# PSUM bank plan of the first pass: column transposes alternating over two banks, and mirror transposes moved to the column-sum bank in groups of three blocks

A Trainium2 kernel in raw Bass, reviewed for correctness before it was run.

## The reference

~~~python
import numpy as np
import jax
import jax.numpy as jnp
def _softmax(x, axis=-1):
    return jax.nn.softmax(x, axis=axis)
def _gelu(x):
    return jax.nn.gelu(x, approximate=True)
def _silu(x):
    return jax.nn.silu(x)
def _sigmoid(x):
    return jax.nn.sigmoid(x)
def _layernorm(x, axis=-1, eps=1e-05):
    m = jnp.mean(x, axis=axis, keepdims=True)
    v = jnp.var(x, axis=axis, keepdims=True)
    return (x - m) / jnp.sqrt(v + eps)
def _scatter_add(tgt, idx, src, axis=0):
    return tgt.at[idx].add(src)
def _segment_sum(src, seg, n):
    return jax.ops.segment_sum(src, seg, n)
kernel_name = 'mk_adj_resnorm_d1_adj_r2_fb550d'
def setup_inputs(seed: int=0):
    np.random.seed(seed)
    _w = jnp.asarray
    def _rec_inputs():
        import jax
        import jax.numpy as jnp
        _gk = jax.random.key(seed)
        x = 7.22e-05 + 1 * jax.random.normal(jax.random.fold_in(_gk, 1), (2048, 512), jnp.float32)
        _w = (1.0 + jnp.arange(2048, dtype=jnp.float32)) ** (-0.5)
        _w = _w / _w.mean()
        _pij = jnp.clip(0.000976562 * _w[:, None] * _w[None, :], 0.0, 1.0)
        _a = jax.random.uniform(jax.random.fold_in(_gk, 2), (2048, 2048)) < _pij
        _a = jnp.logical_or(_a, jnp.swapaxes(_a, -1, -2))
        _a = jnp.logical_or(_a, jnp.eye(2048, dtype=bool))
        _af = _a.astype(jnp.float32)
        _d = jnp.maximum(_af.sum(-1), 1.0) ** (-0.5)
        _af = _af * _d[..., :, None] * _d[..., None, :]
        adj = _af
        return (x, adj)
    x, adj = _rec_inputs()
    def _L0_gnn_setup():
        import jax, jax.numpy as jnp
        import numpy as np
        N = 4096
        D = 512
        def adjacent_mat(adj):
            adj = adj + jnp.eye(adj.shape[0], dtype=adj.dtype)
            deg = jnp.sum(adj, axis=1)
            dinv = jnp.where(deg > 0, deg ** (-0.5), 0.0).astype(adj.dtype)
            return dinv[:, None] * adj * dinv[None, :]
        key = jax.random.key(seed)
        k1, k2 = jax.random.split(key)
        x = jax.random.normal(k1, (N, D), dtype=jnp.float32)
        Coefficient2 = 1e-08 * jnp.ones((N, N), dtype=jnp.float32)
        A = jax.random.uniform(k2, (N, N), dtype=jnp.float32)
        return {'x': x, 'Coefficient2': Coefficient2, 'A': A}
    _L0_gnn_all = _L0_gnn_setup()
    _L0_gnn_in = {k: v for k, v in _L0_gnn_all.items() if k in ()}
    del _L0_gnn_all
    return {'x': x, 'adj': adj}
def reference(x, adj):
    import jax
    import jax.numpy as jnp
    def _L0_gnn_ref(x, Coefficient2, A):
        import jax, jax.numpy as jnp
        import numpy as np
        N = 4096
        D = 512
        def adjacent_mat(adj):
            adj = adj + jnp.eye(adj.shape[0], dtype=adj.dtype)
            deg = jnp.sum(adj, axis=1)
            dinv = jnp.where(deg > 0, deg ** (-0.5), 0.0).astype(adj.dtype)
            return dinv[:, None] * adj * dinv[None, :]
        A_c = jax.lax.stop_gradient(A)
        adj = adjacent_mat((A_c + A_c.T) * 0.5)
        y = Coefficient2 @ adj
        y = y @ x
        return y
    x = _layernorm(x + _L0_gnn_ref(x, adj, adj), axis=-1)
    return x
_drawn_inputs = setup_inputs
def setup_inputs(seed=0):
    import zlib
    import numpy as np
    out = dict(_drawn_inputs(seed))
    spreads = {}
    factors = {}
    for name, (base, spread) in spreads.items():
        noise = np.random.default_rng([zlib.crc32(name.encode()), seed]).standard_normal(out[name].shape)
        drawn = base * np.exp(spread * noise) if base else spread * noise
        out[name] = jnp.asarray(drawn.astype(out[name].dtype))
    for name, factor in factors.items():
        out[name] = (out[name] * factor).astype(out[name].dtype)
    return out
~~~

## The kernel before

This version passed the check below.

~~~python
def build(nc, x, adj, out):
    from contextlib import ExitStack
    import concourse.bass as bass
    from concourse import mybir
    F32, F32R = mybir.dt.float32, mybir.dt.float32r
    ALU = mybir.AluOpType
    ACT = mybir.ActivationFunctionType
    AXIS = mybir.AxisListType
    P = 128
    N, D = x.shape
    NB = N // P
    G = 4
    NR = NB - G
    CB = 4
    NC = NB // CB
    S = 32
    NS = P // S
    SLOTS = 6
    KEPT = 4
    HALVED = 5
    FIRST_LOW = [5, 6, 8]
    F = 4
    PANEL = NB * P * F
    LOT = G * P * F
    EPS = 1e-5
    TINY = 1e-30
    REST = [3, 2, 1] + list(range(NR - 1, G - 1, -1))
    MADE = list(range(NR, NB)) + [0] + REST
    GROUPS = [3, 0, 2, 1]
    a_rows = adj.rearrange("(b p) (n c) -> b p n c", p=P, c=P)
    a_cols = adj.rearrange("(k p) (m c) -> m p k c", p=P, c=P)
    a_strips = adj.rearrange("(m q u) (g s c) -> m s q u g c", u=NS, q=S, s=NS, c=P)
    x_rows = x.rearrange("(b p) d -> b p d", p=P)
    out_rows = out.rearrange("(b p) d -> b p d", p=P)
    ctx = ExitStack()
    with ctx:
        place = [1152]
        def at(name, shape, dt, offset):
            return nc.alloc_sbuf_tensor_at(name, shape, dt, offset=offset)
        def room(size):
            offset = place[0]
            place[0] += -(-size // 32) * 32
            return offset
        def sb(name, shape, dt):
            size = F
            for n in shape[1:]:
                size *= n
            return at(name, shape, dt, room(size))
        def sem(name):
            return ctx.enter_context(nc.semaphore(name))
        u_hi = sb("u_hi", [P, NB, D], F32R)
        u_lo_at = room(NB * D * F)
        u_lo = at("u_lo", [P, NB, D], F32R, u_lo_at)
        u_x = at("u_x", [P, NB, D], F32, u_lo_at)
        store_at = room((NR - 1) * PANEL)
        store = at("store", [P, NB, NR - 1, P], F32, store_at)
        store_lo = at("store_lo", [P, NB, NR - 1, P], F32R, store_at)
        w_hi_at = room(2 * PANEL)
        w_hi = at("w_hi", [P, 2, NB, P], F32R, w_hi_at)
        early_at = place[0]
        col_slots = [sb(f"col_slot{j}", [P, NB - 2 - j, P], F32) for j in range(3)]
        c0_at = room(PANEL)
        c0 = at("c0", [P, NB, P], F32, c0_at)
        c0_lo = at("c0_lo", [P, NB, P], F32R, c0_at)
        col_acc = sb("col_acc", [P, NB - 1, P], F32)
        lots_at = room(KEPT * 2 * LOT)
        lots_s, lots_r = [[at(f"lots_{name}{j}", [P, n, 2, G, P], dt, where) for j, (n, where) in
                           enumerate(((KEPT, lots_at), (SLOTS - KEPT, w_hi_at + PANEL)))]
                          for name, dt in (("s", F32), ("r", F32R))]
        w_next = at("w_next", [P, NB, P], F32R, early_at)
        x_res = at("x_res", [P, 2, D], F32, early_at)
        y_out = at("y_out", [P, 2, D], F32, early_at + 2 * D * F)
        z3_at = early_at + PANEL
        z0_at = z3_at + 2 * CB * D * F
        z_raw_at = z0_at + 2 * CB * D * F
        z_raw = at("z_raw", [P, 2, 2, D], F32R, z_raw_at)
        assert z_raw_at + 2 * 2 * D * F <= place[0]
        def panel(p, of=store):
            return of[:, :, p - 1]
        z_early = {g: at(f"z{g}", [P, 2, CB, D], F32R, where) for g, where in ((3, z3_at), (0, z0_at))}
        z_panels = {2: 2, 1: 10}
        strips = [panel(p).rearrange("p (u g) c -> p u g c", u=NS) for p in (1, 9)]
        turned = [panel(p) for p in (8, 7)]
        w2_lo = [panel(p, store_lo) for p in (6, 5)]
        def z_tile(g, h, t):
            if g in z_early:
                return z_early[g][:, h, t]
            k, p = 4 * t + 2 * h, z_panels[g]
            return store_lo[:, k:k + 2, p - 1:p + 1].rearrange("p k m c -> p k (m c)")
        def z_strip(g, part, t):
            if g in z_early:
                return z_early[g][part:part + S, :, t]
            p = z_panels[g]
            return store_lo[part:part + S, 4 * t:4 * t + 4, p - 1:p + 1].rearrange("p k m c -> p k (m c)")
        ident = sb("ident", [P, P], F32)
        ident2 = sb("ident2", [P, P], F32)
        ones = sb("ones", [P, 1], F32)
        mhalf = sb("mhalf", [P, 1], F32)
        part_sum = sb("part_sum", [P, NB, 5], F32)
        row_sum = sb("row_sum", [P, NB], F32)
        deg = sb("deg", [P, NB], F32)
        deg_pos = sb("deg_pos", [P, NB], F32)
        deg_safe = sb("deg_safe", [P, NB], F32)
        deg_pow = sb("deg_pow", [P, NB], F32)
        dinv = sb("dinv", [P, NB], F32)
        dinv_half = sb("dinv_half", [P, NB], F32)
        stats = sb("stats", [P, 2, 6], F32)
        mean_var = sb("mean_var", [P, 2, 2], F32)
        var_eps = sb("var_eps", [P, 2], F32)
        rstd = sb("rstd", [P, 2], F32)
        ps = ctx.enter_context(nc.psum_tensor("ps", [P, 8, CB * P], F32))
        acc_last = [ps[:, m] for m in range(G)]
        acc_first = ps[:, G]
        idle = ps[:, G + 1, 0:P]
        csum = ps[:, G + 1]
        tp = [ps[:, n].rearrange("p (b c) -> p b c", c=P) for n in (G + 2, G + 3)]
        parked = [ps[:, m].rearrange("p (b c) -> p b c", c=P) for m in range(G)]
        acc_rest = [ps[:, G + 3], csum, ps[:, G + 2], ps[:, 0]]
        acc2 = [ps[:, 1], ps[:, 2]]
        s_const = sem("constants_made")
        s_ident = sem("ident_made")
        s_in = [sem(f"step_loaded{k}") for k in range(NB)]
        s_half = [sem(f"step_half_loaded{k}") for k in range(1, HALVED)]
        s_tail = [sem(f"row_tail_loaded{k}") for k in range(1, HALVED)]
        s_in0 = [sem(f"step0_part_loaded{h}") for h in range(3)]
        s_tm0 = sem("row0_mirrored_in_psum")
        s_x = [sem(f"x_loaded{k}") for k in range(NB)]
        s_tc = sem("cols_transposed")
        s_add = sem("row_chunk_added")
        s_c0 = sem("col0_chunk_stored")
        s_d0 = sem("col0_diag_added")
        s_diag = sem("store_diag_added")
        s_diagl = sem("lot_diag_added")
        s_tm = sem("row_mirrored_in_psum")
        s_mir = sem("mirror_stored")
        s_mhi = sem("corner_hi_ready")
        s_mlo = sem("corner_lo_ready")
        s_near = sem("next_col_acc_made")
        s_ca = sem("last_col_acc_made")
        s_cb = sem("col_acc_made")
        s_ones = sem("col_sum_in_psum")
        s_rsum = sem("row_summed")
        s_deg = sem("deg_made")
        s_safe = sem("deg_safe_made")
        s_pos = sem("deg_pos_made")
        s_pow = sem("deg_pow_made")
        s_dinv = sem("dinv_made")
        s_dhalf = sem("dinv_half_made")
        s_uh = sem("u_hi_ready")
        s_ul = sem("u_lo_ready")
        s_whi = sem("lot_hi_ready")
        s_wlo = sem("lot_lo_ready")
        s_p0hi = sem("panel0_hi_ready")
        s_p0lo = sem("panel0_lo_ready")
        s_prod = sem("step_multiplied")
        s_hi = sem("rest_hi_ready")
        s_lo = sem("rest_lo_ready")
        s_mm = sem("rest_panel_done")
        s_zh = sem("z_hi_ready")
        s_zl = sem("z_lo_ready")
        s_zstrip = [sem(f"z_in_strips{j}") for j in range(2)]
        s_row2 = [sem(f"strips_loaded{j}") for j in range(2)]
        s_at = sem("strips_turned")
        s_hi2 = sem("hi2_ready")
        s_lo2 = sem("lo2_ready")
        s_mm2 = sem("panel2_done")
        s_xres = [sem(f"xres_loaded{j}") for j in range(2)]
        s_res = sem("residual_added")
        s_stat = sem("stats_made")
        s_var = sem("var_made")
        s_veps = sem("var_eps_made")
        s_rstd = sem("rstd_made")
        s_y = sem("y_normalised")
        s_out = [sem(f"out_stored{j}") for j in range(2)]
        block = ctx.enter_context(nc.Block())
        def slot_of(k):
            return KEPT + k if k < SLOTS - KEPT else k % KEPT
        def lot(k, lots, part):
            j = slot_of(k)
            return lots[0][:, j, part] if j < KEPT else lots[1][:, j - KEPT, part]
        def lot_sum(k):
            return lot(k, lots_s, 0)
        def lot_lo(k):
            return lot(k, lots_r, 0)
        def lot_hi(k):
            return lot(k, lots_r, 1)
        def row(k, b0, b1):
            if b1 == 1:
                return c0[:, 0:1]
            if b0 >= NR:
                return lot_sum(k)[:, b0 - NR:b1 - NR]
            return store[:, k, b0 - 1:b1 - 1]
        def col(k, b0, b1):
            return c0[:, b0:b1] if k == 0 else col_slots[(k - 1) % 3][:, b0 - k - 1:b1 - k - 1]
        def chunks_of(k):
            if k == 0:
                return [(0, 1), (1, 5), (5, 9), (9, NR), (NR, NB)]
            return [(b, min(b + CB, NR)) for b in range(k, NR, CB)] + [(max(k, NR), NB)]
        def chunk_at(k):
            return sum(len(chunks_of(j)) for j in range(k))
        def mirrors_of(k):
            parts = [(i, max(b0, k + 1), b1) for i, (b0, b1) in enumerate(chunks_of(k)) if b1 > k + 1]
            return parts[-1:] + parts[:-1]
        def mirror_at(k):
            return sum(len(mirrors_of(j)) for j in range(1, min(k, NR)))
        MIRRORS = mirror_at(NR)
        FIRST = chunks_of(0)[1:]
        FIRST = [(0, FIRST[0][1])] + FIRST[1:]
        def first_group(k):
            return next(n for n, (b0, b1) in enumerate(FIRST) if b0 <= k < b1)
        def near_chunk(k):
            return chunk_at(k) + next(i for i, (b0, b1) in enumerate(chunks_of(k)) if b0 <= k + 1 < b1) + 1
        def last_part(k):
            return (max(k + 2, NR), NB) if k + 2 < NB else None
        def main_part(k):
            return (k + 2, NR) if k + 2 < NR else None
        def last_parts(k):
            return sum(last_part(j) is not None for j in range(k))
        def main_parts(k):
            return sum(main_part(j) is not None for j in range(k))
        def done_by(k):
            if k < 2 or k >= NR:
                return (G + 1) * max(k, 0)
            return (G + 1) * k - (1 if k == 2 else 2 if k == 3 else 3 if k < 8 else G + 1)
        def bank_of(k, i):
            return i % 2 if k < 2 else 0
        def hi_of(n):
            return w_next if n == 1 else w_hi[:, (n + 1) % 2 if n == 0 else n % 2]
        def w_hi2(j):
            return w_hi[:, 1 - j]
        def place_of(m):
            return S * (m % CB), m // CB
        def z_before(n):
            return 64 * (n // 2)
        @block.sync
        def _(sp):
            def load_first():
                for h, (b0, b1) in enumerate(((1, 5), (5, NR), (NR, NB))):
                    sp.dma_start(c0[:, b0:b1], a_cols[0, :, b0:b1]).then_inc(s_in0[h], 16)
                    if h == 0:
                        sp.dma_start(c0[:, 0:1], a_rows[0, :, 0:1]).then_inc(s_in0[h], 16)
                    sp.dma_start(row(0, b0, b1), a_rows[0, :, b0:b1]).then_inc(s_in0[h], 16)
                sp.dma_start(u_x[:, 0], x_rows[0]).then_inc(s_x[0], 16)
            def load_step(k):
                early = s_half[k - 1] if k < HALVED else s_in[k]
                if k < HALVED:
                    sp.dma_start(row(k, k, k + CB), a_rows[k, :, k:k + CB]).then_inc(early, 16)
                elif k < NR:
                    sp.dma_start(store[:, k, k - 1:NR - 1], a_rows[k, :, k:NR]).then_inc(early, 16)
                if k < NB - 1:
                    if k > 3:
                        sp.wait_ge(s_tc, chunk_at(k - 2))
                    b = k + 2 * CB if k < HALVED else NB
                    sp.dma_start(col(k, k + 1, b), a_cols[k, :, k + 1:b]).then_inc(early, 16)
                    if k < HALVED:
                        sp.dma_start(row(k, k + CB, NR), a_rows[k, :, k + CB:NR]).then_inc(s_tail[k - 1], 16)
                    if b < NB:
                        sp.dma_start(col(k, b, NB), a_cols[k, :, b:NB]).then_inc(s_in[k], 16)
                if k >= SLOTS:
                    sp.wait_ge(s_prod, k - KEPT + 1)
                b = max(k, NR)
                sp.dma_start(lot_sum(k)[:, b - NR:G], a_rows[k, :, b:NB]).then_inc(s_in[k], 16)
                sp.dma_start(u_x[:, k], x_rows[k]).then_inc(s_x[k], 16)
            def z_to_strips(n):
                part, g = place_of(MADE[n])
                sp.wait_ge(s_zl, n + 1)
                for t in (0, 2, 1, 3):
                    sp.dma_start(z_strip(g, part, t).bitcast(F32),
                                 z_raw[S * t:S * t + S, n % 2].bitcast(F32)).then_inc(s_zstrip[n % 2], 16)
            def load_strips(q, j):
                for s in (0, 2, 1, 3):
                    sp.dma_start(strips[j][S * s:S * s + S], a_strips[q, s]).then_inc(s_row2[j], 16)
            load_first()
            for k in range(1, NB):
                load_step(k)
            for n in range(NB):
                z_to_strips(n)
                if n == 7:
                    sp.wait_ge(s_mm, 3)
                    load_strips(0, 0)
                if n == 10:
                    sp.wait_ge(s_mm, 6)
                    load_strips(1, 1)
                if n == 12:
                    for j in range(2):
                        sp.dma_start(x_res[:, j], x_rows[j]).then_inc(s_xres[j], 16)
            def next_panel(q, j):
                sp.wait_ge(s_at, NC * (q + 1))
                load_strips(q + 2, j)
                sp.wait_ge(s_res, q + 1)
                sp.dma_start(x_res[:, j], x_rows[q + 2]).then_inc(s_xres[j], 16)
                store_out(q, j)
            def store_out(q, j):
                sp.wait_ge(s_y, q + 1)
                sp.dma_start(out_rows[q], y_out[:, j]).then_inc(s_out[j], 16)
            with sp.Fori(0, NB // 2 - 1) as i:
                for j in range(2):
                    next_panel(2 * i + j, j)
            for j in range(2):
                store_out(NB - 2 + j, j)
            for j in range(2):
                sp.wait_ge(s_out[j], 16 * (NB // 2))
        @block.gpsimd
        def _(pool):
            nc.gpsimd.memset(ident[:], 0.0).then_inc(s_const, 1)
            nc.gpsimd.memset(ones[:], 1.0).then_inc(s_const, 1)
            nc.gpsimd.memset(ident2[:], 0.0).then_inc(s_const, 1)
            nc.gpsimd.memset(mhalf[:], -0.5).then_inc(s_const, 1)
            pool.wait_ge(s_const, 4)
            for t, v in ((ident, 1.0), (ident2, 2.0)):
                nc.gpsimd.affine_select(out=t[:], in_=t[:], compare_op=ALU.not_equal, fill=v, base=0,
                                        pattern=[[-1, P]], channel_multiplier=1).then_inc(s_ident, 1)
            pool.wait_ge(s_ident, 2)
            def accumulate(k, b0, b1, signal):
                nc.gpsimd.tensor_tensor(col_acc[:, b0 - 1:b1 - 1], col_acc[:, b0 - 1:b1 - 1], row(k, b0, b1),
                                        ALU.add).then_inc(signal, 1)
            def invert_root(k):
                pool.wait_ge(s_safe, k + 1)
                nc.gpsimd.tensor_tensor(deg_pow[:, k:k + 1], deg_safe[:, k:k + 1], mhalf[:],
                                        ALU.pow).then_inc(s_pow, 1)
                pool.wait_ge(s_pow, k + 1)
                pool.wait_ge(s_pos, k + 1)
                nc.gpsimd.tensor_tensor(dinv[:, k:k + 1], deg_pow[:, k:k + 1], deg_pos[:, k:k + 1],
                                        ALU.mult).then_inc(s_dinv, 1)
            for k in range(NB):
                invert_root(k)
                if k >= 1 and main_part(k):
                    pool.wait_ge(s_ul, k + 1)
                    pool.wait_ge(s_wlo, k + 1)
                    accumulate(k, *main_part(k), s_cb)
                if k + 1 < NB - 1:
                    pool.wait_ge(s_add, near_chunk(k + 1))
                    pool.wait_ge(s_ca, last_parts(k + 1))
                    pool.wait_ge(s_cb, main_parts(k + 1))
                    pool.wait_ge(s_near, k + 1)
                    accumulate(k + 1, k + 2, k + 3, s_near)
                if 1 <= k < NR:
                    diag = store[:, k, k - 1]
                    nc.gpsimd.tensor_tensor(diag, diag, ident2[:], ALU.add).then_inc(s_diag, 1)
            def rstd_of(q, j):
                pool.wait_ge(s_veps, q + 1)
                nc.gpsimd.tensor_tensor(rstd[:, j:j + 1], var_eps[:, j:j + 1], mhalf[:], ALU.pow).then_inc(s_rstd, 1)
            with pool.Fori(0, NB // 2) as i:
                for j in range(2):
                    rstd_of(2 * i + j, j)
        @block.tensor
        def _(pe):
            def passes(out_, hi, lo, mov_hi, mov_lo, first, last):
                nc.tensor.matmul(out_, hi, mov_hi, start=first, stop=False)
                nc.tensor.matmul(out_, hi, mov_lo, start=False, stop=False)
                return nc.tensor.matmul(out_, lo, mov_hi, start=False, stop=last)
            def keep_busy(n):
                for _ in range(n):
                    nc.tensor.transpose(idle, ident[:], ident[:])
            def first_step():
                for i, (b0, b1) in enumerate(chunks_of(0)):
                    if i == 2:
                        keep_busy(19)
                    if i in (0, 2, 4):
                        pe.wait_ge(s_in0[i // 2], 48 if i == 0 else 32)
                    if i >= 2:
                        pe.wait_ge(s_add, i - 1)
                    for b in range(b0, b1):
                        last = nc.tensor.transpose(tp[i % 2][:, b - b0], c0[:, b], ident[:])
                    last.then_inc(s_tc, 1)
                    if i >= 2:
                        mirror_first(i - 1)
                mirror_first(NC)
            def mirror_first(i):
                b0, b1 = chunks_of(0)[i]
                pe.wait_ge(s_add, i + 1)
                for b in range(b0, b1):
                    last = nc.tensor.transpose(parked[i - 1][:, b - b0], row(0, b, b + 1)[:, 0], ident[:])
                last.then_inc(s_tm0, 1)
            def transpose_cols(k, i, b0, b1):
                pe.wait_ge(s_add, chunk_at(k) + i - (k == 1 and i > 0))
                if k > NR + 1:
                    pe.wait_ge(s_mlo, k - 1 - NR)
                for b in range(b0, b1):
                    src = row(k, b, b + 1) if b == k else col(k, b, b + 1)
                    last = nc.tensor.transpose(tp[bank_of(k, i)][:, b - b0], src[:, 0], ident[:])
                last.then_inc(s_tc, 1)
            def mirror(k, n, i, b0, b1):
                pe.wait_ge(s_add, chunk_at(k) + i + 1)
                if n:
                    pe.wait_ge(s_mir, n)
                for b in range(b0, b1):
                    last = nc.tensor.transpose(tp[1][:, b - b0], row(k, b, b + 1)[:, 0], ident[:])
                last.then_inc(s_tm, 1)
            def mirror_corner(k):
                pe.wait_ge(s_diagl, k - NR + 1)
                pe.wait_ge(s_add, chunk_at(k + 2))
                for b in range(k + 1, NB):
                    last = nc.tensor.transpose(tp[0][:, b - k - 1], row(k, b, b + 1)[:, 0], ident[:])
                last.then_inc(s_tm, 1)
            def col_sums(k):
                pe.wait_ge(s_near, k)
                pe.wait_ge(s_deg, k)
                nc.tensor.matmul(csum[:, k:k + 1], col_acc[:, k - 1], ones[:], start=True, stop=True).then_inc(s_ones, 1)
            def multiply_unit(k, m):
                if m == 0:
                    pe.wait_ge(s_ul, k + 1)
                    pe.wait_ge(s_wlo, k + 1)
                    if k > NR:
                        pe.wait_ge(s_mlo, k - NR)
                if m < G:
                    if k == 0:
                        pe.wait_ge(s_c0, m + 1)
                    last = passes(acc_last[m], lot_hi(k)[:, m], lot_lo(k)[:, m], u_hi[:, k], u_lo[:, k],
                                  k == 0, k == NB - 1)
                else:
                    pe.wait_ge(s_p0lo, first_group(k) + 1)
                    last = passes(acc_first, w_hi[:, 0, k], c0_lo[:, k], u_hi[:, k], u_lo[:, k],
                                  k == 0, k == NB - 1)
                    last.then_inc(s_prod, 1)
            def multiply_rest(n, tiles):
                p = REST[n]
                for t in tiles:
                    if n == 0 and t == 0:
                        pe.wait_ge(s_mir, MIRRORS)
                    if t % CB == 0:
                        pe.wait_ge(s_lo, NC * n + t // CB + 1)
                    last = passes(acc_rest[n % 4], hi_of(n)[:, t], store_lo[:, t, p - 1], u_hi[:, t], u_lo[:, t],
                                  t == 0, t == NB - 1)
                if t == NB - 1:
                    last.then_inc(s_mm, 1)
            pe.wait_ge(s_ident, 2)
            keep_busy(20)
            first_step()
            keep_busy(20)
            units = [(j, m) for j in range(NB) for m in range(G + 1)]
            for k in range(1, NB):
                cols_left = list(enumerate(chunks_of(k)))
                mirrors_left = [(mirror_at(k - 1) + n, m) for n, m in enumerate(mirrors_of(k - 1))] if 2 <= k <= NR else []
                units_left = units[done_by(k - 1):done_by(k)]
                if k < HALVED:
                    pe.wait_ge(s_half[k - 1], 32)
                else:
                    pe.wait_ge(s_in[k], 16 * ((k < NR) + (k < NB - 1) + 1))
                if k > NR:
                    t = CB * (k - NR - 1)
                    cols_left = []
                    transpose_cols(k, 0, *chunks_of(k)[0])
                    col_sums(k)
                    multiply_rest(0, [t])
                    mirror_corner(k - 1)
                    multiply_rest(0, range(t + 1, t + CB))
                first = k <= NR
                while cols_left or mirrors_left or units_left:
                    if cols_left:
                        i, (b0, b1) = cols_left.pop(0)
                        if k < HALVED and i == 2:
                            pe.wait_ge(s_tail[k - 1], 16)
                            pe.wait_ge(s_in[k], 32)
                        transpose_cols(k, i, b0, b1)
                    if mirrors_left:
                        n, (i, b0, b1) = mirrors_left.pop(0)
                        mirror(k - 1, n, i, b0, b1)
                    if units_left and (units_left[0][0] < k - 1 or k == 1 or not cols_left and not mirrors_left):
                        multiply_unit(*units_left.pop(0))
                    if first:
                        col_sums(k)
                        first = False
            multiply_rest(0, range(CB * (NB - NR - 1), NB - 1))
            for unit in units[done_by(NB - 1):]:
                multiply_unit(*unit)
            multiply_rest(0, range(NB - 1, NB))
            for n in range(1, len(REST)):
                if n == 2:
                    pe.wait_ge(s_mlo, G - 1)
                elif n > 2:
                    pe.wait_ge(s_zl, n + 2 if n > 3 else 1)
                multiply_rest(n, range(NB))
            def multiply2(q, j, ready=lambda i: None):
                for i, g in enumerate(GROUPS):
                    ready(i)
                    pe.wait_ge(s_lo2, NC * q + i + 1)
                    for t in range(CB):
                        last = passes(acc2[j], w_hi2(j)[:, CB * g + t], w2_lo[j][:, CB * g + t],
                                      z_tile(g, 0, t), z_tile(g, 1, t),
                                      i == 0 and t == 0, i == NC - 1 and t == CB - 1)
                last.then_inc(s_mm2, 1)
            def z_ready(i):
                for j in range(2):
                    pe.wait_ge(s_zstrip[j], 128 * (i + 1))
            multiply2(0, 0, z_ready)
            multiply2(1, 1)
            with pe.Fori(1, NB // 2) as i:
                for j in range(2):
                    q = 2 * i + j
                    pe.wait_ge(s_res, q - 1)
                    multiply2(q, j)
        @block.scalar
        def _(act):
            def lot_high(k):
                if k < NR:
                    act.wait_ge(s_add, chunk_at(k + 1))
                else:
                    act.wait_ge(s_diagl, k - NR + 1)
                b = max(k, NR) - NR
                nc.scalar.activation(lot_hi(k)[:, b:G], lot_sum(k)[:, b:G], ACT.Copy).then_inc(s_whi, 1)
            def store_mirrors(k, n0, n1):
                for n, (i, b0, b1) in list(enumerate(mirrors_of(k)))[n0:n1]:
                    act.wait_ge(s_tm, mirror_at(k) + n + 1)
                    nc.scalar.activation(store[:, b0:b1, k - 1], tp[1][:, 0:b1 - b0], ACT.Copy).then_inc(s_mir, 1)
            def corner_high(k):
                act.wait_ge(s_tm, MIRRORS + k - NR + 1)
                act.wait_ge(s_prod, NB - KEPT)
                j = slot_of(k + 1)
                nc.scalar.activation(lots_r[0][:, j:j + NB - 1 - k, 1, k - NR], tp[0][:, 0:NB - 1 - k],
                                     ACT.Copy).then_inc(s_mhi, 1)
            def store_first(n):
                act.wait_ge(s_tm0, n + 1)
                b0, b1 = chunks_of(0)[n + 1]
                nc.scalar.activation(c0[:, b0:b1], parked[n][:, 0:b1 - b0], ACT.Copy).then_inc(s_c0, 1)
            def first_sum(b0, b1, signal):
                nc.scalar.activation(col_acc[:, b0 - 1:b1 - 1], row(0, b0, b1), ACT.Copy).then_inc(signal, 1)
            def first_high(n):
                act.wait_ge(s_c0, n + 1)
                if n == 0:
                    act.wait_ge(s_d0, 1)
                b0, b1 = FIRST[n]
                nc.scalar.activation(w_hi[:, 0, b0:b1], c0[:, b0:b1], ACT.Copy).then_inc(s_p0hi, 1)
            def u_high(k):
                act.wait_ge(s_x[k], 16)
                act.wait_ge(s_dinv, k + 1)
                nc.scalar.activation(u_hi[:, k], u_x[:, k], ACT.Copy, scale=dinv[:, k:k + 1]).then_inc(s_uh, 1)
            def rest_high(n, cs=range(NC)):
                if n == 0:
                    act.wait_ge(s_prod, SLOTS - KEPT)
                elif n == 1:
                    act.wait_ge(s_tc, chunk_at(NB))
                elif n == 2:
                    act.wait_ge(s_prod, NB)
                else:
                    act.wait_ge(s_mm, n - 1 if n > 3 else 1)
                act.wait_ge(s_mir, mirror_at(REST[0] + 1) if n == 0 else MIRRORS)
                act.wait_ge(s_diag, REST[0] if n == 0 else NR - 1)
                for c in cs:
                    nc.scalar.activation(hi_of(n)[:, CB * c:CB * c + CB], store[:, CB * c:CB * c + CB, REST[n] - 1],
                                         ACT.Copy).then_inc(s_hi, 1)
            def z_high(n, src):
                m = MADE[n]
                if n >= 2:
                    act.wait_ge(s_zstrip[n % 2], z_before(n))
                nc.scalar.activation(z_raw[:, n % 2, 0], src, ACT.Copy, scale=dinv_half[:, m:m + 1]).then_inc(s_zh, 1)
            def z_rest(n):
                act.wait_ge(s_mm, n + 1)
                z_high(G + 1 + n, acc_rest[n % 4])
            for k in range(NB):
                if 1 <= k - 1 < NR:
                    store_mirrors(k - 1, 0, 1)
                if 2 <= k <= NR:
                    u_high(k - 1)
                if 1 <= k - 1 < NR:
                    store_mirrors(k - 1, 1, NC)
                if k > NR:
                    corner_high(k - 1)
                if k == 0:
                    for n in range(NC - 1):
                        store_first(n)
                lot_high(k)
                if k == 0:
                    first_sum(*last_part(0), s_ca)
                if k == 0 or k >= NR:
                    u_high(k)
                if k == 0:
                    store_first(NC - 1)
                    first_sum(1, 2, s_near)
                    first_sum(*main_part(0), s_cb)
                if k < len(FIRST):
                    first_high(k)
                if NR - NC < k <= NR:
                    rest_high(0, range(k - 1 - NR + NC, k - NR + NC))
            rest_high(1)
            act.wait_ge(s_prod, NB)
            act.wait_ge(s_dhalf, 1)
            z_high(0, acc_last[0])
            z_high(1, acc_last[1])
            rest_high(2)
            z_high(2, acc_last[2])
            z_high(3, acc_last[3])
            z_high(4, acc_first)
            z_rest(0)
            rest_high(3)
            z_rest(1)
            for n in range(2, len(REST) - 2):
                z_rest(n)
                rest_high(n + 2)
            def high2(q, j):
                act.wait_ge(s_mm2, q - 1)
                high2_chunks(q, j)
            def high2_chunks(q, j):
                for i, g in enumerate(GROUPS):
                    act.wait_ge(s_at, NC * q + i + 1)
                    nc.scalar.activation(w_hi2(j)[:, CB * g:CB * g + CB], turned[j][:, CB * g:CB * g + CB],
                                         ACT.Copy).then_inc(s_hi2, 1)
            z_rest(len(REST) - 2)
            high2_chunks(0, 0)
            z_rest(len(REST) - 1)
            high2_chunks(1, 1)
            with act.Fori(1, NB // 2) as i:
                for j in range(2):
                    high2(2 * i + j, j)
        @block.vector
        def _(dve):
            def add_chunk(k, i, b0, b1):
                dve.wait_ge(s_tc, chunk_at(k) + i + 1)
                if 1 <= k < HALVED and i == 1:
                    dve.wait_ge(s_tail[k - 1], 16)
                w = row(k, b0, b1)
                bank = tp[bank_of(k, i)]
                nc.vector.scalar_tensor_tensor(w, bank[:, 0:b1 - b0], 1.0, w, ALU.mult, ALU.add,
                                               accum_out=part_sum[:, k, i:i + 1]).then_inc(s_add, 1)
            def degrees(k):
                n = len(chunks_of(k))
                dve.wait_ge(s_add, chunk_at(k + 1))
                if n > 1:
                    nc.vector.tensor_reduce(row_sum[:, k:k + 1], part_sum[:, k, 0:n], AXIS.X, ALU.add).then_inc(s_rsum, 1)
                else:
                    nc.vector.tensor_scalar(row_sum[:, k:k + 1], part_sum[:, k, 0:1], 1.0, None, ALU.mult).then_inc(s_rsum, 1)
                dve.wait_ge(s_rsum, k + 1)
                if k == 0:
                    nc.vector.tensor_scalar(deg[:, 0:1], row_sum[:, 0:1], 0.5, None, ALU.mult).then_inc(s_deg, 1)
                else:
                    dve.wait_ge(s_ones, k)
                    nc.vector.tensor_scalar(deg[:, k:k + 1], csum[:, k:k + 1], row_sum[:, k:k + 1], 0.5, ALU.add,
                                            ALU.mult).then_inc(s_deg, 1)
                dve.wait_ge(s_deg, k + 1)
                nc.vector.tensor_scalar(deg_safe[:, k:k + 1], deg[:, k:k + 1], 1.0, TINY, ALU.add,
                                        ALU.max).then_inc(s_safe, 1)
                nc.vector.tensor_scalar(deg_pos[:, k:k + 1], deg[:, k:k + 1], -1.0, None, ALU.is_gt).then_inc(s_pos, 1)
            def sum_lot(k):
                b0, b1 = last_part(k)
                nc.vector.tensor_tensor(col_acc[:, b0 - 1:b1 - 1], col_acc[:, b0 - 1:b1 - 1], row(k, b0, b1),
                                        ALU.add).then_inc(s_ca, 1)
            def first_low(n):
                dve.wait_ge(s_p0hi, n + 1)
                b0, b1 = FIRST[n]
                nc.vector.tensor_tensor(c0_lo[:, b0:b1], c0[:, b0:b1], w_hi[:, 0, b0:b1], ALU.subtract).then_inc(s_p0lo, 1)
            def lot_low(k):
                dve.wait_ge(s_whi, k + 1)
                dve.wait_ge(s_ca, last_parts(k + 1))
                if k + 1 >= NR:
                    dve.wait_ge(s_near, min(k + 1, NB - 1))
                if k == 0:
                    dve.wait_ge(s_tm0, NC)
                elif k < NR:
                    dve.wait_ge(s_tm, mirror_at(k) + 1)
                elif NR <= k < NB - 1:
                    dve.wait_ge(s_tm, MIRRORS + k - NR + 1)
                b = max(k, NR) - NR
                nc.vector.tensor_tensor(lot_lo(k)[:, b:G], lot_sum(k)[:, b:G], lot_hi(k)[:, b:G],
                                        ALU.subtract).then_inc(s_wlo, 1)
            def corner_low(k):
                dve.wait_ge(s_mhi, k - NR + 1)
                j = slot_of(k + 1)
                slots = slice(j, j + NB - 1 - k)
                nc.vector.tensor_tensor(lots_r[0][:, slots, 0, k - NR], tp[0][:, 0:NB - 1 - k],
                                        lots_r[0][:, slots, 1, k - NR], ALU.subtract).then_inc(s_mlo, 1)
            def u_low(k):
                dve.wait_ge(s_uh, k + 1)
                nc.vector.scalar_tensor_tensor(u_lo[:, k], u_x[:, k], dinv[:, k:k + 1], u_hi[:, k],
                                               ALU.mult, ALU.subtract).then_inc(s_ul, 1)
            def rest_low(n, cs=range(NC)):
                dve.wait_ge(s_cb, main_parts(REST[0] if n == 0 else NB))
                dve.wait_ge(s_near, REST[0] if n == 0 else NB - 1)
                for c in cs:
                    dve.wait_ge(s_hi, NC * n + c + 1)
                    tiles = slice(CB * c, CB * c + CB)
                    nc.vector.tensor_tensor(store_lo[:, tiles, REST[n] - 1], store[:, tiles, REST[n] - 1],
                                            hi_of(n)[:, tiles], ALU.subtract).then_inc(s_lo, 1)
            def z_low(n, src):
                m = MADE[n]
                dve.wait_ge(s_zh, n + 1)
                nc.vector.scalar_tensor_tensor(z_raw[:, n % 2, 1], src, dinv_half[:, m:m + 1], z_raw[:, n % 2, 0],
                                               ALU.mult, ALU.subtract).then_inc(s_zl, 1)
            dve.wait_ge(s_ident, 2)
            for k in range(NB):
                n = len(chunks_of(k))
                for i, (b0, b1) in enumerate(chunks_of(k)):
                    add_chunk(k, i, b0, b1)
                    if k == 1 and i == 0:
                        first_low(0)
                    if 2 <= k < NR and i == 0:
                        lot_low(k - 1)
                    if 2 <= k < NR and i == 1:
                        u_low(k - 1)
                degrees(k)
                if k == 0:
                    nc.vector.tensor_tensor(c0[:, 0], c0[:, 0], ident2[:], ALU.add).then_inc(s_d0, 1)
                if k >= 1 and last_part(k):
                    dve.wait_ge(s_ca, last_parts(k))
                    sum_lot(k)
                if k == 0:
                    dve.wait_ge(s_dinv, 1)
                    lot_low(0)
                    u_low(0)
                if k >= NR and last_part(k):
                    dve.wait_ge(s_ca, last_parts(k + 1))
                if NR <= k < NB - 1:
                    dve.wait_ge(s_near, k + 1)
                if k >= NR:
                    diag = lot_sum(k)[:, k - NR]
                    nc.vector.tensor_tensor(diag, diag, ident2[:], ALU.add).then_inc(s_diagl, 1)
                if k > NR:
                    corner_low(k - 1)
                if k >= NR:
                    lot_low(k - 1)
                if k == NR:
                    u_low(k - 1)
                if k >= NR:
                    u_low(k)
                if k in FIRST_LOW:
                    first_low(FIRST_LOW.index(k) + 1)
                if NR - NC < k <= NR:
                    rest_low(0, range(k - 1 - NR + NC, k - NR + NC))
            lot_low(NB - 1)
            nc.vector.tensor_scalar(dinv_half[:], dinv[:], 0.5, None, ALU.mult).then_inc(s_dhalf, 1)
            rest_low(1)
            z_low(0, acc_last[0])
            z_low(1, acc_last[1])
            rest_low(2)
            z_low(2, acc_last[2])
            z_low(3, acc_last[3])
            z_low(4, acc_first)
            def z_rest(n):
                z_low(G + 1 + n, acc_rest[n % 4])
            def turn(q, i, j):
                g = GROUPS[i]
                nc.vector.transpose(turned[j][:, CB * g:CB * g + CB].rearrange("p t (q u) -> p u t q", u=NS),
                                    strips[j][:, :, g].rearrange("p u (t b) -> p u t b", b=S)).then_inc(s_at, 1)
            def low2(q, i, j):
                dve.wait_ge(s_hi2, NC * q + i + 1)
                tiles = slice(CB * GROUPS[i], CB * GROUPS[i] + CB)
                nc.vector.tensor_tensor(w2_lo[j][:, tiles], turned[j][:, tiles], w_hi2(j)[:, tiles],
                                        ALU.subtract).then_inc(s_lo2, 1)
            z_rest(0)
            rest_low(3)
            z_rest(1)
            for n in range(2, len(REST) - 2):
                z_rest(n)
                rest_low(n + 2)
                if n >= len(REST) - 4:
                    q = n - (len(REST) - 4)
                    dve.wait_ge(s_row2[q], 64)
                    dve.wait_ge(s_mm, n + 1)
                    for i in range(NC):
                        turn(q, i, q)
            z_rest(len(REST) - 2)
            for i in range(NC):
                low2(0, i, 0)
            z_rest(len(REST) - 1)
            for i in range(NC):
                low2(1, i, 1)
            def panel2(q, i, j):
                dve.wait_ge(s_row2[j], 64 * i + 64)
                dve.wait_ge(s_lo2, NC * (q - 1))
                turn(q, 0, j)
                dve.wait_ge(s_mm2, q - 1)
                for c in range(1, NC):
                    turn(q, c, j)
                    low2(q, c - 1, j)
                low2(q, NC - 1, j)
            def finish(q, i, j, again):
                dve.wait_ge(s_xres[j], 16 * i + 16)
                if again:
                    dve.wait_ge(s_out[j], 16 * i)
                dve.wait_ge(s_mm2, q + 1)
                nc.vector.tensor_tensor(y_out[:, j], acc2[j], x_res[:, j], ALU.add).then_inc(s_res, 1)
                dve.wait_ge(s_res, q + 1)
                nc.vector.bn_stats(stats[:, j], y_out[:, j]).then_inc(s_stat, 1)
                dve.wait_ge(s_ident, 2)
                dve.wait_ge(s_stat, q + 1)
                nc.vector.bn_aggr(mean_var[:, j], stats[:, j]).then_inc(s_var, 1)
                dve.wait_ge(s_var, q + 1)
                nc.vector.tensor_scalar(var_eps[:, j:j + 1], mean_var[:, j, 1:2], EPS, None,
                                        ALU.add).then_inc(s_veps, 1)
                dve.wait_ge(s_rstd, q + 1)
                nc.vector.tensor_scalar(y_out[:, j], y_out[:, j], mean_var[:, j, 0:1], rstd[:, j:j + 1],
                                        ALU.subtract, ALU.mult).then_inc(s_y, 1)
            finish(0, 0, 0, False)
            panel2(2, 1, 0)
            finish(1, 0, 1, False)
            with dve.Fori(1, NB // 2 - 1) as i:
                for j in range(2):
                    q = 2 * i + j
                    panel2(q + 1, i + j, 1 - j)
                    finish(q, i, j, True)
            panel2(NB - 1, NB // 2 - 1, 1)
            finish(NB - 2, NB // 2 - 1, 0, True)
            finish(NB - 1, NB // 2 - 1, 1, True)
def kernel(x, adj):
    import numpy as np
    import concourse.bacc as bacc
    from concourse import mybir
    from concourse.bass_utils import run_bass_kernel_spmd
    nc = bacc.Bacc("TRN2", target_bir_lowering=False, num_devices=1, dynamic_dma_scratch_size=1024)
    arrays = {"x": np.ascontiguousarray(x), "adj": np.ascontiguousarray(adj)}
    aps = [nc.dram_tensor(n, a.shape, mybir.dt.float32, kind="ExternalInput").ap() for n, a in arrays.items()]
    out = nc.dram_tensor("out", arrays["x"].shape, mybir.dt.float32, kind="ExternalOutput").ap()
    build(nc, *aps, out)
    return run_bass_kernel_spmd(nc, [arrays], core_ids=[0]).results[0]["out"]
~~~

## The change

The change lets the column transposes of steps 1 to 11 alternate between `tp[0]` and `tp[1]`, so TensorE can fill one bank while VectorE adds out of the other. To free `tp[1]`, the mirror transposes move to `tm`, the first three 128-column blocks of bank 5, and `csum` shrinks to that bank's last block. Mirrors are cut from the high end into groups of at most three blocks. `lot_mirrored` tells VectorE when every mirror that reads a lot has run, and `u_low` is placed ahead of `lot_low` to give those mirrors time.

~~~diff
--- before.py
+++ after.py
@@ -111,12 +111,13 @@
         ps = ctx.enter_context(nc.psum_tensor("ps", [P, 8, CB * P], F32))
         acc_last = [ps[:, m] for m in range(G)]
         acc_first = ps[:, G]
         idle = ps[:, G + 1, 0:P]
-        csum = ps[:, G + 1]
+        csum = ps[:, G + 1, (CB - 1) * P:]
         tp = [ps[:, n].rearrange("p (b c) -> p b c", c=P) for n in (G + 2, G + 3)]
+        tm = ps[:, G + 1].rearrange("p (b c) -> p b c", c=P)
         parked = [ps[:, m].rearrange("p (b c) -> p b c", c=P) for m in range(G)]
-        acc_rest = [ps[:, G + 3], csum, ps[:, G + 2], ps[:, 0]]
+        acc_rest = [ps[:, G + 3], ps[:, G + 1], ps[:, G + 2], ps[:, 0]]
         acc2 = [ps[:, 1], ps[:, 2]]
         s_const = sem("constants_made")
         s_ident = sem("ident_made")
         s_in = [sem(f"step_loaded{k}") for k in range(NB)]
@@ -198,10 +199,12 @@
             return [(b, min(b + CB, NR)) for b in range(k, NR, CB)] + [(max(k, NR), NB)]
         def chunk_at(k):
             return sum(len(chunks_of(j)) for j in range(k))
         def mirrors_of(k):
-            parts = [(i, max(b0, k + 1), b1) for i, (b0, b1) in enumerate(chunks_of(k)) if b1 > k + 1]
-            return parts[-1:] + parts[:-1]
+            ends = [(max(b - CB + 1, k + 1), b) for b in range(NB, k + 1, 1 - CB)]
+            return [(next(i for i, (c0, c1) in enumerate(chunks_of(k)) if c0 < b1 <= c1), b0, b1) for b0, b1 in ends]
+        def lot_mirrored(k):
+            return mirror_at(k) + sum(b1 > NR for _, _, b1 in mirrors_of(k))
         def mirror_at(k):
             return sum(len(mirrors_of(j)) for j in range(1, min(k, NR)))
         MIRRORS = mirror_at(NR)
         FIRST = chunks_of(0)[1:]
@@ -222,9 +225,9 @@
             if k < 2 or k >= NR:
                 return (G + 1) * max(k, 0)
             return (G + 1) * k - (1 if k == 2 else 2 if k == 3 else 3 if k < 8 else G + 1)
         def bank_of(k, i):
-            return i % 2 if k < 2 else 0
+            return (chunk_at(k) + i) % 2 if k < NR else 0
         def hi_of(n):
             return w_next if n == 1 else w_hi[:, (n + 1) % 2 if n == 0 else n % 2]
         def w_hi2(j):
             return w_hi[:, 1 - j]
@@ -372,9 +375,9 @@
                 for b in range(b0, b1):
                     last = nc.tensor.transpose(parked[i - 1][:, b - b0], row(0, b, b + 1)[:, 0], ident[:])
                 last.then_inc(s_tm0, 1)
             def transpose_cols(k, i, b0, b1):
-                pe.wait_ge(s_add, chunk_at(k) + i - (k == 1 and i > 0))
+                pe.wait_ge(s_add, chunk_at(k) + i - (k < NR))
                 if k > NR + 1:
                     pe.wait_ge(s_mlo, k - 1 - NR)
                 for b in range(b0, b1):
                     src = row(k, b, b + 1) if b == k else col(k, b, b + 1)
@@ -384,9 +387,9 @@
                 pe.wait_ge(s_add, chunk_at(k) + i + 1)
                 if n:
                     pe.wait_ge(s_mir, n)
                 for b in range(b0, b1):
-                    last = nc.tensor.transpose(tp[1][:, b - b0], row(k, b, b + 1)[:, 0], ident[:])
+                    last = nc.tensor.transpose(tm[:, b - b0], row(k, b, b + 1)[:, 0], ident[:])
                 last.then_inc(s_tm, 1)
             def mirror_corner(k):
                 pe.wait_ge(s_diagl, k - NR + 1)
                 pe.wait_ge(s_add, chunk_at(k + 2))
@@ -501,9 +504,9 @@
                 nc.scalar.activation(lot_hi(k)[:, b:G], lot_sum(k)[:, b:G], ACT.Copy).then_inc(s_whi, 1)
             def store_mirrors(k, n0, n1):
                 for n, (i, b0, b1) in list(enumerate(mirrors_of(k)))[n0:n1]:
                     act.wait_ge(s_tm, mirror_at(k) + n + 1)
-                    nc.scalar.activation(store[:, b0:b1, k - 1], tp[1][:, 0:b1 - b0], ACT.Copy).then_inc(s_mir, 1)
+                    nc.scalar.activation(store[:, b0:b1, k - 1], tm[:, 0:b1 - b0], ACT.Copy).then_inc(s_mir, 1)
             def corner_high(k):
                 act.wait_ge(s_tm, MIRRORS + k - NR + 1)
                 act.wait_ge(s_prod, NB - KEPT)
                 j = slot_of(k + 1)
@@ -552,9 +555,9 @@
                     store_mirrors(k - 1, 0, 1)
                 if 2 <= k <= NR:
                     u_high(k - 1)
                 if 1 <= k - 1 < NR:
-                    store_mirrors(k - 1, 1, NC)
+                    store_mirrors(k - 1, 1, NB)
                 if k > NR:
                     corner_high(k - 1)
                 if k == 0:
                     for n in range(NC - 1):
@@ -645,9 +648,9 @@
                     dve.wait_ge(s_near, min(k + 1, NB - 1))
                 if k == 0:
                     dve.wait_ge(s_tm0, NC)
                 elif k < NR:
-                    dve.wait_ge(s_tm, mirror_at(k) + 1)
+                    dve.wait_ge(s_tm, lot_mirrored(k))
                 elif NR <= k < NB - 1:
                     dve.wait_ge(s_tm, MIRRORS + k - NR + 1)
                 b = max(k, NR) - NR
                 nc.vector.tensor_tensor(lot_lo(k)[:, b:G], lot_sum(k)[:, b:G], lot_hi(k)[:, b:G],
@@ -682,11 +685,11 @@
                     add_chunk(k, i, b0, b1)
                     if k == 1 and i == 0:
                         first_low(0)
                     if 2 <= k < NR and i == 0:
+                        u_low(k - 1)
+                    if 2 <= k < NR and i == 1:
                         lot_low(k - 1)
-                    if 2 <= k < NR and i == 1:
-                        u_low(k - 1)
                 degrees(k)
                 if k == 0:
                     nc.vector.tensor_tensor(c0[:, 0], c0[:, 0], ident2[:], ALU.add).then_inc(s_d0, 1)
                 if k >= 1 and last_part(k):
~~~

## The check

The check is the build for the chip, then a run in the instruction-level simulator with its race detector on. The run must end, and the outputs must be finite and agree with the reference within bounds. The ways it can end:

A. it passes
B. a data race: two accesses to the same memory (SBUF, PSUM or DRAM) that nothing orders, a PSUM bank conflict among them
C. a semaphore race: a wait that different increments can meet, or an increment or clear that is not ordered with a wait and can change what the wait sees
D. deadlock or hang: instructions wait on each other for ever, whether the build finds the cycle, the simulator stops, or the run times out
E. NaN or inf turns up in an output or on the way
F. wrong values: finite, but they differ from the reference by more than the check allows
G. a read of memory that was never written or still holds another tile's data, or an access out of bounds
H. the build refuses the kernel: no space, an operand or instruction that the hardware rules do not allow, or a check of the builder such as low-precision accumulation
I. the chip stops the program with an error

## The review, before the run

NB=16, NR=12, CB=4. Chunks per step are 5, then 4 (steps 1–3), 3 (4–7), 2 (8–11) and 1 (12–15), so `chunk_at(2)`=9 and `chunk_at(12)`=37.

**Column banks 6 and 7: safe.** Chunk number c goes to bank c%2, which continues step 0's `tp[i % 2]`. For k<NR, `pe.wait_ge(s_add, chunk_at(k) + i - (k < NR))` waits for c-1 adds, so chunk c-2, the last user of that bank, has been read. From step 12 on, bank 0 is used with the full count. `add_chunk` uses the same `bank_of`. `multiply_rest(0)` takes bank 7 only after step 12's full wait.

**Mirror indices: safe.** For k=1 the groups are (13,16), (10,13), (7,10), (4,7), (2,4). No group exceeds three blocks, so `tm` uses columns 0–383 and `csum[:, k]` uses columns 385–399. The bytes are disjoint. MIRRORS is 37, and PE, ACT and DVE all count through `mirror_at`. The chunk chosen by `c0 < b1 <= c1` is the last one a group needs, and adds come in order.

**Lot reuse: safe.** Groups ending at 16 and 13 read blocks 12–15. `lot_mirrored(k)` counts exactly those two before `lot_low` overwrites `lot_sum`.

**Deadlock: none found.** `lot_low(k-1)` follows add 1 of step k and needs mirror #1. PE issues that mirror after column chunk 1, and it needs only ACT's first mirror store. `u_high` needs `s_dinv`, which comes from the previous step's degrees. Steps 2–11 all have at least two chunks, so the `i == 1` branch always runs.

**Bank 5 deserves the least trust.** It now has three users: PE writes `tm` and `csum`, ACT reads `tm`, and DVE reads `csum`. The Trainium skill's PSUM page says that two engines on one bank and quadrant at once collide even at disjoint columns, so separate bytes are not enough.

First pair, PE mirror against DVE degree. In step 2, `mirror(1, 0, 3, 13, 16)` waits for `s_add >= 9`. That same ninth add releases `degrees(1)`, which reduces and then reads `csum[:, 1:2]` in bank 5. `s_ones >= 1` was met by PE earlier and does not hold back the mirror. PE does not wait for `s_deg >= 2` until `col_sums(2)`, which comes after the mirror. The transposes into bank 5 and the DVE read therefore have no order between them. The same happens for every k from 2 to 12.

Second pair, ACT mirror store against PE column sum. After mirror #0, `s_tm` releases `store_mirrors(k-1, 0, 1)`, which reads `tm`. PE meanwhile goes on to `col_sums(k)`, which waits only for `s_near >= k` (Pool) and `s_deg >= k` (DVE). Neither implies ACT's `s_mir`. The first PE wait on that store is in mirror #1, which comes after `col_sums`. In step 2 there is not even a multiply unit between, because `units_left[0][0] < k - 1` is 1<1. PE writes column 386 while ACT may be reading columns 0–383.

ACT's later `tm` reads and DVE's `csum` read in `degrees(k)` are likewise unordered.

The earlier version kept `csum` alone in its bank among cross-engine users. Its `pe.wait_ge(s_deg, k)` has no byte-level reason, since each k has its own column. It makes sense only as a bank guard against DVE. The new `tm` writes and reads have no matching guard: mirrors lack `s_deg` and `col_sums` lacks `s_mir`.

**Numerics and later use: safe.** Values and splits are unchanged. `start=True` clears bits, not data, so `csum` survives the mirrors. `multiply_rest(1)` takes bank 5 after MIRRORS and after all degrees. If only overlapping bytes were checked, the kernel would probably pass.

A 0.21, B 0.70, C 0.02, D 0.03, E 0.005, F 0.015, G 0.01, H 0.005, I 0.005.
Forecast: B.

## The result

The version failed with a data race.

~~~text
PsumBankConflict: PSUM bank conflict (core 0): DVE READ(ps) and the earlier PE WRITE(ps) both use PSUM bank 5, partitions 0-31, and nothing orders them: the earlier instruction is PE instruction #128 and engine DVE is only synchronized with PE instructions through #115. Two engines may not access one 2048-byte PSUM bank within the same 32-partition quadrant at the same time, reads included and whether or not their bytes overlap (here partitions 0-127 on PE and 0-127 on DVE): the bank is one single-ported RAM per partition and the hardware does not arbitrate. On trn2 the NEFF runs to completion and NRT reports TRAINIUM_NC_ERROR_TYPE_PSUM_COLLISION (NRT_EXEC_COMPLETED_WITH_ERR, code 1004), a colliding read can return corrupted data and a colliding Activation or DVE write is mostly dropped; measured for every pairing of a PE write, an Activation read or write and a DVE read or write in one block, clean across quadrants and across banks. Order the two with a semaphore wait, or put them on different banks. (neuron-cc's scheduler fences such pairs, in a pass concourse does not run; Tile serializes the accesses to each PSUM bank.)
Prior Instruction I-743 :  PE Matmult out=[dt.float32@ps_set+2816:[[4096, 128], [1, 128]]] in=[dt.float32@ident_71_set:[[128, 128], [1, 128]], dt.float32@lots_s1_62_set+1408:[[2048, 128], [1, 128]]] start_tensor_calc=True stop_tensor_calc=True is_transpose=True tile_size=(128, 128) tile_position=(0, 0)  update:S[row_mirrored_in_psum]++1
Current Instruction I-2649 : DVE TensorScalarPtr wait:S[col_sum_in_psum]>=1 out=[dt.float32@deg_77_set+1:[[16, 128], [1, 1]]] in=[dt.float32@ps_set+2945:[[4096, 128], [1, 1]], dt.float32@row_sum_76_set+1:[[16, 128], [1, 1]], 0.5] op0=AluOpType.add reverse0=False op1=AluOpType.mult reverse1=False apply_transpose=False is_tensor_scalar_addr=False is_scalar_tensor_tensor=False is_tensor_tensor_scan=False negate_second_output=False  update:S[deg_made]++1
~~~

## The repair

A later version passed the same check. Against the failing version:

~~~diff
--- before.py
+++ after.py
@@ -97,6 +97,7 @@
         ones = sb("ones", [P, 1], F32)
         mhalf = sb("mhalf", [P, 1], F32)
         part_sum = sb("part_sum", [P, NB, 5], F32)
+        csum_s = sb("csum_s", [P, NB], F32)
         row_sum = sb("row_sum", [P, NB], F32)
         deg = sb("deg", [P, NB], F32)
         deg_pos = sb("deg_pos", [P, NB], F32)
@@ -140,6 +141,7 @@
         s_ca = sem("last_col_acc_made")
         s_cb = sem("col_acc_made")
         s_ones = sem("col_sum_in_psum")
+        s_csr = sem("col_sum_stored")
         s_rsum = sem("row_summed")
         s_deg = sem("deg_made")
         s_safe = sem("deg_safe_made")
@@ -383,10 +385,14 @@
                     src = row(k, b, b + 1) if b == k else col(k, b, b + 1)
                     last = nc.tensor.transpose(tp[bank_of(k, i)][:, b - b0], src[:, 0], ident[:])
                 last.then_inc(s_tc, 1)
-            def mirror(k, n, i, b0, b1):
+            def mirror(k, n, i, b0, b1, with_sums):
                 pe.wait_ge(s_add, chunk_at(k) + i + 1)
                 if n:
                     pe.wait_ge(s_mir, n)
+                if with_sums:
+                    col_sums(k + 1)
+                else:
+                    pe.wait_ge(s_csr, k + (n > mirror_at(k)))
                 for b in range(b0, b1):
                     last = nc.tensor.transpose(tm[:, b - b0], row(k, b, b + 1)[:, 0], ident[:])
                 last.then_inc(s_tm, 1)
@@ -398,7 +404,7 @@
                 last.then_inc(s_tm, 1)
             def col_sums(k):
                 pe.wait_ge(s_near, k)
-                pe.wait_ge(s_deg, k)
+                pe.wait_ge(s_csr, k - 1)
                 nc.tensor.matmul(csum[:, k:k + 1], col_acc[:, k - 1], ones[:], start=True, stop=True).then_inc(s_ones, 1)
             def multiply_unit(k, m):
                 if m == 0:
@@ -448,7 +454,7 @@
                     multiply_rest(0, [t])
                     mirror_corner(k - 1)
                     multiply_rest(0, range(t + 1, t + CB))
-                first = k <= NR
+                first = k == 1
                 while cols_left or mirrors_left or units_left:
                     if cols_left:
                         i, (b0, b1) = cols_left.pop(0)
@@ -458,7 +464,7 @@
                         transpose_cols(k, i, b0, b1)
                     if mirrors_left:
                         n, (i, b0, b1) = mirrors_left.pop(0)
-                        mirror(k - 1, n, i, b0, b1)
+                        mirror(k - 1, n, i, b0, b1, n == mirror_at(k - 1) + 1)
                     if units_left and (units_left[0][0] < k - 1 or k == 1 or not cols_left and not mirrors_left):
                         multiply_unit(*units_left.pop(0))
                     if first:
@@ -506,6 +512,9 @@
                 for n, (i, b0, b1) in list(enumerate(mirrors_of(k)))[n0:n1]:
                     act.wait_ge(s_tm, mirror_at(k) + n + 1)
                     nc.scalar.activation(store[:, b0:b1, k - 1], tm[:, 0:b1 - b0], ACT.Copy).then_inc(s_mir, 1)
+            def store_sums(k):
+                act.wait_ge(s_ones, k)
+                nc.scalar.activation(csum_s[:, k:k + 1], csum[:, k:k + 1], ACT.Copy).then_inc(s_csr, 1)
             def corner_high(k):
                 act.wait_ge(s_tm, MIRRORS + k - NR + 1)
                 act.wait_ge(s_prod, NB - KEPT)
@@ -556,7 +565,11 @@
                 if 2 <= k <= NR:
                     u_high(k - 1)
                 if 1 <= k - 1 < NR:
-                    store_mirrors(k - 1, 1, NB)
+                    store_mirrors(k - 1, 1, 2)
+                if k >= 1:
+                    store_sums(k)
+                if 1 <= k - 1 < NR:
+                    store_mirrors(k - 1, 2, NB)
                 if k > NR:
                     corner_high(k - 1)
                 if k == 0:
@@ -626,8 +639,8 @@
                 if k == 0:
                     nc.vector.tensor_scalar(deg[:, 0:1], row_sum[:, 0:1], 0.5, None, ALU.mult).then_inc(s_deg, 1)
                 else:
-                    dve.wait_ge(s_ones, k)
-                    nc.vector.tensor_scalar(deg[:, k:k + 1], csum[:, k:k + 1], row_sum[:, k:k + 1], 0.5, ALU.add,
+                    dve.wait_ge(s_csr, k)
+                    nc.vector.tensor_scalar(deg[:, k:k + 1], csum_s[:, k:k + 1], row_sum[:, k:k + 1], 0.5, ALU.add,
                                             ALU.mult).then_inc(s_deg, 1)
                 dve.wait_ge(s_deg, k + 1)
                 nc.vector.tensor_scalar(deg_safe[:, k:k + 1], deg[:, k:k + 1], 1.0, TINY, ALU.add,
~~~

## Which parts matter

Each of these was run through the same check:

- only the part of the repair at lines 100 to 100 (from `row_sum = sb("row_sum", [P, NB], F32)`) of the failing version: failed with a data race, as before
- only the part of the repair at lines 451 to 451 (from `first = k <= NR`) of the failing version: failed with a data race, as before
- the repair without its part at lines 390 to 401 (from `for b in range(b0, b1):`) of the failing version: failed with a data race ("PsumBankConflict: PSUM bank conflict (core 0): PE WRITE(ps) and the earlier Activation READ(ps) both use PSUM bank 5, partitions 0-31, and nothing orders them: the earlier instruction is Activation instruction #11 and engine PE is only synchronized with Activation instructions through #10. Two engines may not access one 2048-byte PSUM bank within the same 32-partition quadrant at the same time, reads included and whether or not their bytes overlap (here partitions 0-127 on Activation and 0-127 on PE): the bank is one single-ported RAM per partition and t")
- the repair without its part at lines 451 to 451 (from `first = k <= NR`) of the failing version: failed with a data race ("PsumBankConflict: PSUM bank conflict (core 0): Activation READ(ps) and the earlier PE WRITE(ps) both use PSUM bank 5, partitions 0-31, and nothing orders them: the earlier instruction is PE instruction #129 and engine Activation is only synchronized with PE instructions through #128. Two engines may not access one 2048-byte PSUM bank within the same 32-partition quadrant at the same time, reads included and whether or not their bytes overlap (here partitions 0-127 on PE and 0-127 on Activation): the bank is one single-ported RAM per partition and the har")
- the repair without its part at lines 559 to 630 (from `store_mirrors(k - 1, 1, NB)`) of the failing version: deadlocked ("DeadlockException: Deadlock detected! / simulate(): machine quiescent with 21 timeline(s) still parked — deadlock: /   core 0 I-126: parked on SemWait { wait: SyncWait { sync_type: semaphore, id: 146, ant_name: Some("cols_transposed"), wait_mode: sem_ge_imm, wait_value: Some(13), wait_reg: None }, receive_overhead_ns: 0 }")

## Why

**Fault.** The change gives bank 5 a new tenant without ordering it against the old one. `tm = ps[:, G + 1]...` puts the mirror transposes there. `csum = ps[:, G + 1, (CB - 1) * P:]` keeps the column sums in that bank, now in its last block, and VectorE still reads them in `degrees`. The bytes are disjoint but the bank is one.

**The two instructions.** The DVE read is at `ps_set+2945` = 5·512 + 384 + 1, which is `csum[:, 1:2]` in `degrees(1)`. The PE write is at `ps_set+2816` = 5·512 + 256, which is `tm[:, 2]`. Its source offset 1408 = 1024 + 384 is block 3 of lot slot 5, so it is the transpose of block 15, the last one of `mirror(1, 0, 3, 13, 16)`.

**The instruction numbers.**
- The opening `keep_busy`, `first_step` and the second `keep_busy` make 20 + 50 + 20 = 90 PE instructions.
- Step 1 adds 15 column transposes, one column sum and five units of three matmuls. Its last column transpose is #115 and the step ends at #121.
- Step 2 opens with four column transposes (#122–125), then the mirror's three (#126–128).

DVE's newest tie to PE is the wait for the ninth column chunk, which is #115. Its wait on `s_ones` refers to an older instruction. The ninth add on DVE releases `pe.wait_ge(s_add, chunk_at(k) + i + 1)` for the mirror, and DVE itself then goes on to read `csum`. Nothing separates #126–128 from that read.

**A second pair.** ACT's `store_mirrors(1, 0, 1)` reads `tm` while PE goes on to `col_sums(2)`, which waits only for `s_near` and `s_deg`. The repair without line 451 shows this pair. It keeps the old place of `col_sums`, and the tool names PE #129, the instruction right after the mirror, against an ACT read synchronised through #128. The failing version has the same place, though with `s_deg` as the wait. Its own run stopped at the first pair.

**What the repair does.**
- `store_sums` has ACT copy each column sum to `csum_s`, and `degrees` reads that copy after `dve.wait_ge(s_csr, k)`. DVE no longer touches bank 5 in this phase, which removes the reported pair.
- `pe.wait_ge(s_csr, k + (n > mirror_at(k)))` holds a mirror until ACT has copied the sum. Without lines 390–401, which also hold the new `col_sums` call, the check reports a PE write against ACT instruction #11. Counted through ACT's loop, #11 is `store_sums(1)`. Moving the reader to ACT is therefore not enough.
- `col_sums(k + 1)` inside the second mirror comes after `pe.wait_ge(s_mir, n)`, so ACT has read the first mirror. `first = k == 1` removes the old call from steps 2 to 12.
- Splitting `store_mirrors` at 2 lets ACT read the second mirror, then the sum, before PE may write the next mirror.

**The deadlock run.** Without lines 559–630 nothing calls `store_sums`. In step 2 PE issues column chunk 0, then parks in `mirror(1, 0)` on `s_csr >= 1`, which nobody raises. `cols_transposed` stops at 10. The printed wait for 13 fits SP's `load_step(5)`, which waits for `chunk_at(3)`. It is a consequence, not the cause.

This is a cure: the version passes, and each remaining cross-engine pair of mirror and column sum in bank 5 is ordered by a semaphore. The `csum_s` tile alone, and `first = k == 1` alone, leave the race. The declarations and the extra argument only carry the repair.

**Not settled.** No run shows ACT's later `tm` reads against DVE's `csum` read, or the same pairs in later steps. Whether extra `s_deg` and `s_mir` waits could suffice with DVE still reading PSUM was not run.

## On a chip

Yes, if the accesses overlap in time: the Trainium skill's PSUM page reports, from trn2 measurements, that two engines on one bank and quadrant raise `PSUM_COLLISION` (status 1004) even at disjoint columns, and that colliding reads mostly return wrong data, which here could be a wrong column sum in `deg` (the page gives smaller shares for smaller reads, and this one is a single column). Nothing shown tells whether they overlap on a chip in this kernel, since no chip run is printed.

## The review in hindsight

The review was right, and its first pair is the reported one, down to the step: "That same ninth add releases `degrees(1)`, which reduces and then reads `csum[:, 1:2]` in bank 5." The deciding step was to refuse disjoint columns as an answer. Having found `tm` in columns 0–383 and `csum` in 385–399, it still listed the engines per bank and looked for a wait between each pair.

Its second pair, ACT's mirror store against `col_sums`, was borne out by the run that left line 451 alone, where `col_sums` waits for `s_csr` in place of `s_deg`. The remark that `units_left[0][0] < k - 1` is 1<1 is why PE #129 follows the mirror directly.

Its third pair, ACT's later reads against DVE's, and the reach "for every k from 2 to 12" rest on reading only; no run shows them. There is no real flaw in the argument.

## What to carry to other kernels

When a change moves a tile into a PSUM bank that already holds something, list every engine that touches that bank and find a wait for each cross-engine pair, reads included. Disjoint columns do not help, since the PSUM page counts conflicts by bank and 32-partition quadrant. An increment that releases both a write on one engine and a later read on its own engine orders neither against the other. Handing the read to another engine needs its own waits: here the run without the part that holds PE's `s_csr` waits raced again, this time against ACT.
